# A change to a kernel

A Trainium2 kernel in raw Bass for eight cores. Each change is traced through the code before it is run; then its result is given, and at the end why.

## The inputs

From the reference program:

~~~python
kernel_name = 'mk_seq_preln_d1_jaxref_1024_e22fb6'
def setup_inputs(seed: int = 0):
    np.random.seed(seed)
    _w = jnp.asarray
    def _L0_attn_setup():
        import jax, jax.numpy as jnp
        import numpy as np
        import math
        D_MODEL, HEADS, KQ = (1024, 16, 64)
        B, S = (4, 2048)
        key = jax.random.key(seed)
        k0, k1, k2, k3, k4 = jax.random.split(key, 5)
        scale = D_MODEL ** (-0.5)
        return {'x_BSE': jax.random.normal(k0, (B, S, D_MODEL), dtype=jnp.float32), 'w_q': jax.random.normal(k1, (D_MODEL, HEADS, KQ), dtype=jnp.float32) * scale, 'w_k': jax.random.normal(k2, (D_MODEL, HEADS, KQ), dtype=jnp.float32) * scale, 'w_v': jax.random.normal(k3, (D_MODEL, HEADS, KQ), dtype=jnp.float32) * scale, 'w_o': jax.random.normal(k4, (D_MODEL, HEADS, KQ), dtype=jnp.float32) * scale}
    _L0_attn_in = _L0_attn_setup()
    def _L0_ffn_setup():
        import jax, jax.numpy as jnp
        import numpy as np
        N_HEADS = 4
        RAILS = 64
        RAIL_W = 16
        MULT = 4
        N_EMBD = RAILS * RAIL_W
        B, T = (4, 2048)
        key = jax.random.key(seed)
        k1, k2, k3, k4 = jax.random.split(key, 4)
        x = jax.random.normal(k1, (B, T, N_EMBD), dtype=jnp.float32)
        rail_maker = jax.random.normal(k2, (N_HEADS, RAILS, RAIL_W, RAIL_W), dtype=jnp.float32) * 0.02
        rail_up_proj = jax.random.normal(k3, (N_HEADS, RAILS, RAIL_W * MULT, RAIL_W), dtype=jnp.float32) * 0.02
        w_cproj = jax.random.normal(k4, (N_EMBD, N_EMBD * MULT * N_HEADS), dtype=jnp.float32) * 0.02
        return {'x': x, 'rail_maker': rail_maker, 'rail_up_proj': rail_up_proj, 'w_cproj': w_cproj}
    _L0_ffn_in = _L0_ffn_setup()
    _d = {
        "L0_attn_x_BSE": _L0_attn_in["x_BSE"],
        "L0_attn_w_q": _L0_attn_in["w_q"],
        "L0_attn_w_k": _L0_attn_in["w_k"],
        "L0_attn_w_v": _L0_attn_in["w_v"],
        "L0_attn_w_o": _L0_attn_in["w_o"],
        "L0_ffn_rail_maker": _L0_ffn_in["rail_maker"],
        "L0_ffn_rail_up_proj": _L0_ffn_in["rail_up_proj"],
        "L0_ffn_w_cproj": _L0_ffn_in["w_cproj"],
    }
    _x0 = _d["L0_attn_x_BSE"]
    _d["L0_attn_x_BSE"] = jax.random.normal(jax.random.fold_in(jax.random.key(seed), 1), (16, 2048, 1024), dtype=_x0.dtype)
    del _x0
    return _d
~~~

## The kernel

This version passes the check below. Parts that the changes do not touch are left out, as marked.

~~~python
import numpy as np
import ml_dtypes
import concourse.bass as bass
import concourse.mybir as mybir
from concourse.bass_utils import run_bass_kernel_spmd
F32 = mybir.dt.float32
BF16 = mybir.dt.bfloat16
AF = mybir.ActivationFunctionType
ALU = mybir.AluOpType
AX = mybir.AxisListType
S = 2048
E = 1024
NCH = 8
NPAIR = 8
MSHIFT = 60.0
STEPS = [(b, kt) for b in range(4) for kt in range(4 * b + 4)]
NST = len(STEPS)
NIT = NPAIR * NST
DIAG = [i for i, (b, kt) in enumerate(STEPS) if kt >= 4 * b]
BLOCK_END = {i: b for i, (b, kt) in enumerate(STEPS) if kt == 4 * b + 3}
NU = 64
UNITS = [(0, 0), (0, 1), (1, 0), (1, 1), (0, 2), (0, 3), (1, 2), (1, 3)]
UNITS += [(g, tt) for g in range(2, 16) for tt in range(4)]
FIRST = {g: UNITS.index((g, 0)) for g in range(16)}
LAST = {UNITS.index((g, 3)): g for g in range(16)}
SB = 16512
O_X = 0
O_R = (65536, 98304)
O_SL = (131072, 147456)
O_P = 163840
O_DN = 172032
O_W = 180224
O_STG = 188416
O_XC = 196608
O_MEAN = 204800
O_RS = 206848
O_CONST = 208896
UNIT_MM = {"K": 8, "Q": 8, "V": 32, "NK": 4, "NQ": 4, "NX": 1, "BC": 2, "RL": 16, "M": 8, "E": 8, "O": 8}
UNIT_COST = {"K": 4, "Q": 4, "V": 1.3, "NK": 2, "NQ": 2, "NX": 1, "BC": 1, "RL": 1, "M": 4, "E": 4, "O": 4}
def pair_units(s, p):
    names = ["K0", "Q0", "K1", "Q1", "K2", "Q2", "K3", "Q3", "V0", "NK0", "NQ0", "V1", "NX0", "V2", "V3", "BC0"]
    return [(nm[:-1], s, p, int(nm[-1])) for nm in names]
def plan(s):
    if s == 0:
        before = []
        names = ["K0", "Q0", "V0", "K1", "Q1", "K2", "Q2", "K3", "Q3", "NK0", "NQ0", "NX0"]
        for nm in names:
            before.append((nm[:-1], s, 0, int(nm[-1])))
        before.append(("BC", s, 0, 0))
    else:
        before = pair_units(s, 0)
    by_step = []
    for p in range(NPAIR - 1):
        us = pair_units(s, p + 1)
        if s == 0 and p == 0:
            us = [("V", 0, 0, i) for i in range(1, 4)] + us + [("RL", 0, 0, i) for i in range(8)]
        items = [(u, j) for u in us for j in range(UNIT_MM[u[0]])]
        total = sum(UNIT_COST[u[0]] for u, j in items)
        width = [512 - 128 * max(0, kt - 4 * b) for b, kt in STEPS]
        chunks = [[] for _ in STEPS]
        done, t, upto = 0.0, 0, width[0] / sum(width)
        for u, j in items:
            while done / total >= upto and t < NST - 1 and (j == 0 or u[0] not in ("NK", "NQ")):
                t += 1
                upto += width[t] / sum(width)
            chunks[t].append((u, j))
            done += UNIT_COST[u[0]]
        by_step += chunks
    own = [[] for _ in STEPS]
    for i in range(64):
        own[12 + i * 12 // 64].append((("O", s, 0, i // 8), i % 8))
        own[24 + i * 8 // 64].append((("O", s, 1, i // 8), i % 8))
    for i in range(32):
        own[32 + i * 8 // 32].append((("O", s, 2, i // 8), i % 8))
    own[35] += [(("M", s, 1, 0), j) for j in range(8)]
    own[38] += [(("E", s, 1, 0), j) for j in range(8)]
    by_step += own
    behind = [("O", s, 2, ec) for ec in range(4, 8)] + [("O", s, 3, ec) for ec in range(4)]
    behind += [("M", s, 1, 1)] + [("O", s, 3, ec) for ec in range(4, 8)] + [("E", s, 1, 1)]
    return before, by_step, behind
SUMS_BEFORE = {
    ("K", 0): [(k, sp, h) for sp in range(2) for h in range(2) for k in "ME"],
    ("Q", 0): [("M", 2, 0), ("E", 2, 0), ("M", 2, 1), ("E", 2, 1), ("M", 3, 0)],
    ("V", 0): [("E", 3, 0), ("M", 3, 1), ("E", 3, 1)],
}
PLAN = [plan(0), plan(1)]
UID = {}
for _s in range(2):
    _b, _st, _h = PLAN[_s]
    for _u in _b:
        UID[_u] = len(UID)
    for _c in _st:
        for _u, _j in _c:
            if _j == 0:
                UID[_u] = len(UID)
    for _u in _h:
        UID[_u] = len(UID)
NF = len(UID)
def ln_index(s, second, sp):
    return 4 * (2 * s + second) + sp - 4
FF_NORMS = [
    {0: (0, 1, 2), 2: (0, 1, 3), 8: (1, 0, 0), 14: (1, 0, 1), 20: (1, 0, 2), 26: (1, 0, 3)},
    {0: (1, 1, 2), 2: (1, 1, 3)},
]
LN_ORDER = [(s, second, sp) for s in range(2) for second in range(2) for sp in range(4)][4:]
LI = {}
for _s in range(2):
    for _k in sorted(FF_NORMS[_s]):
        LI[FF_NORMS[_s][_k]] = len(LI)
def build_program():
    nc = bass.Bass("TRN2", target_bir_lowering=False)
    xt = nc.dram_tensor("xt", [2, E, S], F32, kind="ExternalInput").ap()
    wqkv = nc.dram_tensor("wqkv", [NPAIR, 3, 128, 1024], F32, kind="ExternalInput").ap()
    wo = nc.dram_tensor("wo", [128, 8192], F32, kind="ExternalInput").ap()
    wcp = nc.dram_tensor("wcp", [16, 128, 8192], F32, kind="ExternalInput").ap()
    mkT = nc.dram_tensor("mkT", [128, 1024], F32, kind="ExternalInput").ap()
    upT = nc.dram_tensor("upT", [128, 4096], F32, kind="ExternalInput").ap()
    y = nc.dram_tensor("y", [2, E, S], F32, kind="ExternalOutput").ap()
    wcpb = nc.dram_tensor("wcpb", [16, 128, 8192], BF16, kind="Internal").ap()
    wob = nc.dram_tensor("wob", [128, 8192], BF16, kind="Internal").ap()
    railsd = nc.dram_tensor("railsd", [128, 4096], BF16, kind="Internal").ap()
# ... lines 122 to 141 left out
    def sb(name, shape, dt, off):
        return nc.alloc_sbuf_tensor_at(name, shape, dt, offset=SB + off)
    xbuf = sb("xbuf", [128, 16384], F32, O_X)
    lnt = [sb("ln1_0", [128, 16384], BF16, O_R[0]), sb("ln1_1", [128, 16384], BF16, O_R[1])]
# ... lines 146 to 155 left out
    ks = [sb("ks%d" % i, [128, 2048], BF16, O_SL[i] + 4096) for i in range(2)]
    vs = [sb("vs%d" % i, [128, 4096], BF16, O_SL[i] + 8192) for i in range(2)]
    wot = [sb("wot%d" % i, [128, 8192], BF16, O_SL[i]) for i in range(2)]
    wff = [sb("wff%d" % i, [128, 8192], BF16, O_SL[i]) for i in range(2)]
# ... lines 160 to 166 left out
    sq = {"K": sb("sqk", [128, 2048], BF16, O_XC), "Q": sb("sqq", [128, 2048], BF16, O_XC + 4096)}
# ... lines 168 to 186 left out
    psS = nc.alloc_psum_tensor("psS", [128, 2048], F32)
    psA = nc.alloc_psum_tensor("psA", [128, 1024], F32)
    psF = nc.alloc_psum_tensor("psF", [128, 1024], F32)
    def fbank(uid):
        return psF[:, 512 * (uid % 2):512 * (uid % 2) + 512]
    def cbank(n):
        b = n % 3
        return psF[:, 0:512] if b == 2 else psA[:, 512 * b:512 * b + 512]
    lbank = psF[:, 512:1024]
    from contextlib import ExitStack
    stack = ExitStack()
    def sem(name):
        return stack.enter_context(nc.semaphore(name))
# ... lines 200 to 204 left out
    rail_ld = sem("rail_ld")
# ... lines 206 to 208 left out
    w_in = {"K": sem("wk_in"), "Q": sem("wq_in"), "V": sem("wv_in")}
# ... lines 210 to 252 left out
    c_add = sem("c_add")
    def slot(s, p):
        return (s + p) % 2
    def wff_of(s, g):
        return wff[(slot(s, 7) + g) % 2]
    def ends(chunk):
        return [u for u, j in chunk if j == UNIT_MM[u[0]] - 1]
    def ln_src(key, c):
        s, second, sp = key
        if s == 1 and not second:
            return stg[c % 4][:]
        return xbuf[:, c * 2048 + sp * 512:c * 2048 + sp * 512 + 512]
    def ln_dst(key, c):
        s, second, sp = key
        t = ln2[s] if second else lnt[s]
        return t[:, c * 2048 + sp * 512:c * 2048 + sp * 512 + 512]
    def diag_index(T):
        return (T // NST) * len(DIAG) + DIAG.index(T % NST)
    def width(it):
        b, kt = STEPS[it % NST]
        return 512 - 128 * max(0, kt - 4 * b)
    def block_index(s, it):
        if 0 <= it < NIT and it % NST in BLOCK_END:
            return (s * NPAIR + it // NST) * 4 + BLOCK_END[it % NST]
        return None
    NV = 6
    def n_mean_bank(sp):
        return psS[:, 512 * sp:512 * sp + 512]
    def n_sqr_bank(sp):
        return psA[:, 512 * (sp % 2):512 * (sp % 2) + 512]
    def wait_unit_out(eng, u):
        eng.wait_ge(f_out[UID[u] % 2], UID[u] // 2 + 1)
    def wait_unit_mm(eng, u):
        eng.wait_ge(f_mm, UID[u] + 1)
    def wait_mean_mm(eng, key):
        if ("M",) + key in UID:
            wait_unit_mm(eng, ("M",) + key)
        else:
            eng.wait_ge(l_mm, 2 * LI[key] + 1)
    def wait_square_mm(eng, key):
        if ("E",) + key in UID:
            wait_unit_mm(eng, ("E",) + key)
        else:
            eng.wait_ge(l_mm, 2 * LI[key] + 2)
    def wait_var(eng, key):
        if ("E",) + key in UID:
            wait_unit_out(eng, ("E",) + key)
        else:
            eng.wait_ge(l_var, LI[key] + 1)
    def tensor(pe):
        def unit(u, j):
            kind, s, p, i = u
            uid = UID[u]
            ps = fbank(uid)
            n = s * NPAIR + p
            end = j == UNIT_MM[kind] - 1
            if j == 0:
# ... lines 310 to 319 left out
            if kind in ("K", "Q"):
                w = wk if kind == "K" else wq
                mm = pe.matmul(ps, w[:, 128 * j:128 * j + 128],
                               lnt[s][:, j * 2048 + i * 512:j * 2048 + i * 512 + 512],
                               start=(j == 0), stop=end)
            elif kind == "V":
                tt, c = divmod(j, 8)
                tok = c * 2048 + i * 512 + tt * 128
                mm = pe.matmul(ps[:, 128 * tt:128 * tt + 128], lnt[s][:, tok:tok + 128],
                               wv[:, 128 * c:128 * c + 128], start=(c == 0), stop=(c == 7))
            elif kind in ("NK", "NQ"):
                if j == 0:
                    pe.wait_ge(sq_ev, 8 * n + 7 + (kind == "NQ"))
                mm = pe.matmul(ps[32 * j:32 * j + 32, :], ind[:], sq[kind[1]][:, 512 * j:512 * j + 512],
                               start=True, stop=True, tile_position=(0, 32 * j))
            elif kind == "NX":
                pe.wait_ge(sp_ev, 2 * n + 2)
                mm = pe.matmul(ps[0:2, 0:8], grp[:, 4:6], spread[:], start=True, stop=True)
            elif kind == "BC":
                if j == 0:
                    pe.wait_ge(bd_ev, n + 1)
                mm = pe.matmul(ps[:, 4 * j:4 * j + 4], sel[:, 128 * j:128 * j + 128], bd[:, 0:4],
                               start=True, stop=True)
            elif kind == "RL":
# ... lines 344 to 346 left out
                G = 4 * i + g
                mm = pe.matmul(ps[32 * t:32 * t + 32, 128 * g:128 * g + 128],
                               mkb[32 * t:32 * t + 32, 32 * G:32 * G + 32],
                               upb[32 * t:32 * t + 32, 128 * G:128 * G + 128],
                               start=True, stop=True, tile_position=(32 * t, 32 * t))
            elif kind == "O":
                if i == 0 and j == 0:
                    pe.wait_ge(wo_in, 16 * (s + 1))
                    pe.wait_ge(avt_ev, (s * NPAIR + 7) * 4 + p + 1)
                mm = pe.matmul(ps, wot[1 - slot(s, 7)][:, 1024 * j + 128 * i:1024 * j + 128 * i + 128],
                               avt[s][:, j * 2048 + p * 512:j * 2048 + p * 512 + 512],
                               start=(j == 0), stop=end)
            else:
                k = ln_index(s, p, i)
                if kind == "M":
                    pe.wait_ge(ln_cast, 8 * k + j + 1)
                else:
                    pe.wait_ge(ln_sq, 8 * k + j + 1)
                mm = pe.matmul(ps, onesm[:], xc[:, 512 * j:512 * j + 512], start=(j == 0), stop=end)
            if end:
                mm.then_inc(f_mm, 1)
        def scores(s, it):
            p, t = divmod(it, NST)
            b, kt = STEPS[t]
            T = s * NIT + it
            w = width(it)
            sl = slot(s, p)
            if t == 0:
                wait_unit_out(pe, ("K", s, p, 3))
                wait_unit_out(pe, ("Q", s, p, 3))
            if it >= 2:
                pe.wait_ge(p_exp, T - 1)
            elif it == 0 and s == 1:
                pe.wait_ge(gelu, 2 * NU)
            for hh in range(2):
                mm = pe.matmul(
                    psS[:, (T % 2) * 1024 + 512 * hh + 512 - w:(T % 2) * 1024 + 512 * hh + 512],
                    ks[sl][64 * hh:64 * hh + 64, 128 * kt:128 * kt + 128],
                    qs[sl][64 * hh:64 * hh + 64, 512 * b + 512 - w:512 * b + 512],
                    start=True, stop=True)
            mm.then_inc(sc_mm, 1)
        def values(s, it):
            p, t = divmod(it, NST)
            b, kt = STEPS[t]
            T = s * NIT + it
            w = width(it)
            bi = (s * NPAIR + p) * 4 + b
            sl = slot(s, p)
            if s == 0 and p == 0:
                if kt == 4 * b:
                    wait_unit_out(pe, ("V", s, p, b))
            elif t == 0:
                wait_unit_out(pe, ("V", s, p, 3))
                wait_unit_out(pe, ("V", s, p, 2))
            if it == 0:
                pe.wait_ge(ones_set, 2 * (s + 1))
            if kt == 0 and bi > 0:
                pe.wait_ge(d_cp, bi)
                pe.wait_ge(n_cp, bi)
            if kt >= 4 * b:
                pe.wait_ge(p_mask, diag_index(T) + 1)
            elif it >= NIT - 2:
                pe.wait_ge(p_exp, T + 1)
            for hh in range(2):
                mm = pe.matmul(
                    psA[:, 512 * hh + 512 - w:512 * hh + 512],
                    vs[sl][:, 256 * kt + 128 * hh:256 * kt + 128 * hh + 128],
                    pt[T % 4][:, 512 * hh + 512 - w:512 * hh + 512],
                    start=(kt == 0), stop=(kt == 4 * b + 3))
            if kt == 4 * b + 3:
                mm.then_inc(av_blk, 1)
        def rail(s, u, h):
            g, tt = UNITS[u]
            G = 2 * g + h
            c = G % 8
            qn = (s * NU + u) * 2 + h
            if qn > s * 2 * NU:
                pe.wait_ge(gelu, qn)
            else:
                pe.wait_ge(p_exp, (s + 1) * NIT)
                pe.wait_ge(rail_ld, 16 * (s + 1))
# ... lines 428 to 435 left out
        def norm_sum(key, square):
            k = ln_index(*key)
            if square:
                pe.wait_ge(l_mean, LI[key] + 1)
            elif LI[key] > 0:
                pe.wait_ge(l_var, LI[key])
            for c in range(NCH):
                pe.wait_ge(ln_sq if square else ln_cast, 8 * k + c + 1)
                mm = pe.matmul(lbank, onesm[:], xc[:, 512 * c:512 * c + 512],
                               start=(c == 0), stop=(c == 7))
            mm.then_inc(l_mm, 1)
        def first_sums(kind, sp, h):
# ... lines 448 to 451 left out
            for c in range(4 * h, 4 * h + 4):
                if kind == "M":
                    mm = pe.matmul(n_mean_bank(sp), onesf[:],
                                   xbuf[:, c * 2048 + sp * 512:c * 2048 + sp * 512 + 512],
                                   start=(c == 0), stop=(c == 7))
                else:
                    if c % 2 == 0:
                        pe.wait_ge(n_sq, NCH * sp + c + 2)
                    mm = pe.matmul(n_sqr_bank(sp), onesm[:], nsq[sp % 2][:, 512 * c:512 * c + 512],
                                   start=(c == 0), stop=(c == 7))
            if h == 1:
                mm.then_inc(n_mean if kind == "M" else n_sqr, 1)
        pe.wait_ge(consts_in, 80)
        for s in range(2):
            before, by_step, behind = PLAN[s]
            if s == 1:
                pe.wait_ge(c_add, NU * NCH)
                pe.wait_ge(l_var, 6)
            else:
                pe.wait_ge(onesf_set, 1)
            for u in before:
# ... lines 473 to 477 left out
            for it in range(NIT + 2):
                if it < NIT:
                    scores(s, it)
                    for u, j in by_step[it]:
                        unit(u, j)
                if it >= 3 and STEPS[(it - 3) % NST][1] == 0:
                    values(s, it - 3)
                if it >= 2 and STEPS[(it - 2) % NST][1] != 0:
                    values(s, it - 2)
            for u in behind:
# ... lines 488 to 491 left out
                for j in range(UNIT_MM[u[0]]):
                    unit(u, j)
            pe.wait_ge(d_cp, (s + 1) * NPAIR * 4)
            pe.wait_ge(n_cp, (s + 1) * NPAIR * 4)
            for u in range(NU):
                g, tt = UNITS[u]
                if u == FIRST[g]:
                    pe.wait_ge(wff_in[(slot(s, 7) + g) % 2], 16 * (8 * s + g // 2 + 1))
                for ec in range(NCH):
                    if ec == 0 and u - 1 in FF_NORMS[s]:
# ... lines 502 to 522 left out
    def scalar(act):
        def cast(key, c):
            s, second, sp = key
            k = ln_index(*key)
            if c == 0:
                if k > 0:
                    wait_square_mm(act, LN_ORDER[k - 1])
                if second:
                    wait_unit_out(act, ("O", s, sp, 7))
                    wait_unit_out(act, ("O", s, sp, 6))
                elif s == 0:
                    act.wait_ge(x_in[sp], 32)
            act.copy(xc[:, 512 * c:512 * c + 512], ln_src(key, c)).then_inc(ln_cast, 1)
        def mean_out(key, ps, out):
            k = ln_index(*key)
            wait_mean_mm(act, key)
            if k > 0:
                act.wait_ge(ln_done, 8 * k)
            act.copy(mean[:], ps)
            act.activation(rs[:], ps, AF.Square).then_inc(out, 1)
        def rstd(key):
            k = ln_index(*key)
            wait_var(act, key)
            act.activation(rs[:], rs[:], AF.Ln, bias=crow[:, 0:1]).then_inc(ln_log, 1)
            act.wait_ge(ln_log, k + 1)
            act.activation(rs[:], rs[:], AF.Exp, scale=-0.5).then_inc(ln_rs, 1)
        def unit(u):
            kind, s, p, i = u
            uid = UID[u]
            if kind == "K":
                wait_unit_mm(act, u)
                act.copy(ks[slot(s, p)][:, 512 * i:512 * i + 512], fbank(uid)).then_inc(f_out[uid % 2], 1)
            elif kind == "M":
                mean_out((s, p, i), fbank(uid), f_out[uid % 2])
        def bound(s, p):
            n = s * NPAIR + p
            act.wait_ge(pr_ev, n + 1)
            act.activation(lpr[:], pr[:], AF.Ln).then_inc(lpr_ev, 1)
            act.wait_ge(lpr_ev, n + 1)
            act.activation(bd[:], lpr[:], AF.Exp, scale=0.5).then_inc(bd_ev, 1)
        def exps(s, it):
            p, t = divmod(it, NST)
            b, kt = STEPS[t]
            T = s * NIT + it
            w = width(it)
            n = s * NPAIR + p
            if t == 0:
                wait_unit_out(act, ("BC", s, p, 0))
            act.wait_ge(sc_mm, T + 1)
            for hh in range(2):
# ... lines 573 to 577 left out
        def den_out(bi):
            act.wait_ge(av_blk, bi + 1)
            if bi >= 2:
                act.wait_ge(avt_ev, bi - 1)
            act.copy(dt_[bi % 2][0:64, :], psA[64:128, 0:512])
            act.copy(dt_[bi % 2][64:128, :], psA[0:64, 512:1024]).then_inc(d_cp, 1)
        def gelus(s, u, h):
            qn = (s * NU + u) * 2 + h
            act.wait_ge(r_mm, qn + 1)
            if u == 1 and h == 0:
                act.wait_ge(avt_ev, (s + 1) * NPAIR * 4)
            act.activation(hT[u % 2][:, 2048 * h:2048 * h + 2048], psS[:], AF.Gelu).then_inc(gelu, 1)
        def first_squares(sp, h):
            act.wait_ge(x_in[2 * sp + h], 16)
            if sp >= 2 and h == 0:
                act.wait_ge(n_sqr, sp - 1)
            for c in range(4 * h, 4 * h + 4):
                xs = xbuf[:, c * 2048 + sp * 512:c * 2048 + sp * 512 + 512]
                act.activation(nsq[sp % 2][:, 512 * c:512 * c + 512], xs, AF.Square).then_inc(n_sq, 1)
        def first_mean(sp):
            act.wait_ge(n_mean, sp + 1)
            if sp >= 2:
                act.wait_ge(n_mul, NV * (sp - 1))
                act.wait_ge(n_mulg, (NCH - NV) * (sp - 1))
            act.activation(nrs[sp % 2][:], n_mean_bank(sp), AF.Square).then_inc(n_msq, 1)
        def first_rstd(sp):
            act.wait_ge(n_var, sp + 1)
            act.activation(nrs[sp % 2][:], nrs[sp % 2][:], AF.Ln, bias=crow[:, 0:1]).then_inc(n_log, 1)
            act.wait_ge(n_log, sp + 1)
            act.activation(nrs[sp % 2][:], nrs[sp % 2][:], AF.Exp, scale=-0.5).then_inc(n_rs, 1)
        def first_q_out(i):
            u = ("Q", 0, 0, i)
            wait_unit_mm(act, u)
            act.copy(qs[slot(0, 0)][:, 512 * i:512 * i + 512], fbank(UID[u])).then_inc(f_out[UID[u] % 2], 1)
        def first_v_out():
            u = ("V", 0, 0, 0)
            wait_unit_mm(act, u)
            vv = vs[slot(0, 0)][:, 0:1024].rearrange("p (t c) -> p t c", c=256)
            pv = fbank(UID[u]).rearrange("p (t c) -> p t c", c=128)
            act.copy(vv[:, :, 0:64], pv[:, :, 0:64])
            act.copy(vv[:, :, 192:256], pv[:, :, 64:128]).then_inc(f_out[UID[u] % 2], 1)
        act.wait_ge(crow_set, 1)
        act.copy(crow[:, 1:2], crow[:, 0:1])
# ... lines 621 to 633 left out
        first_mean(3)
        first_rstd(3)
        first_v_out()
        for i in range(1, 4):
            unit(("K", 0, 0, i))
            first_q_out(i)
        for s in range(2):
            before, by_step, behind = PLAN[s]
            for u in before:
                if u[0] == "BC":
                    bound(s, 0)
                if s == 1:
                    unit(u)
            for it in range(NIT + 2):
                p, t = divmod(it, NST)
                if it < NIT:
                    exps(s, it)
                    if p == 7 and 26 <= t < 34:
                        cast((s, 1, 0), t - 26)
                    for u in ends(by_step[it]):
                        unit(u)
                    if p < 7 and (("V", s, p + 1, 3), 0) in by_step[it]:
                        bound(s, p + 1)
                    if p == 7 and t == 39:
                        rstd((s, 1, 0))
                bi = block_index(s, it - 2)
                if bi is not None:
                    den_out(bi)
            for c in range(NCH):
                cast((s, 1, 1), c)
            for u in behind:
                unit(u)
            gelus(s, 0, 0)
            gelus(s, 0, 1)
            rstd((s, 1, 1))
            for u in range(NU):
                if u - 1 in FF_NORMS[s]:
                    mean_out(FF_NORMS[s][u - 1], lbank, l_mean)
                if u in FF_NORMS[s] and FF_NORMS[s][u][1] == 1:
                    for c in range(NCH):
                        cast(FF_NORMS[s][u], c)
                if u + 1 < NU:
                    gelus(s, u + 1, 0)
# ... lines 677 to 679 left out
    def vector(dve):
        def squares(key):
            k = ln_index(*key)
            wait_mean_mm(dve, key)
            for c in range(NCH):
                dve.tensor_mul(xc[:, 512 * c:512 * c + 512], xc[:, 512 * c:512 * c + 512],
                               xc[:, 512 * c:512 * c + 512]).then_inc(ln_sq, 1)
        def variance(key, ps, out):
            wait_square_mm(dve, key)
            if ("M",) + key in UID:
                wait_unit_out(dve, ("M",) + key)
            else:
                dve.wait_ge(l_mean, LI[key] + 1)
            dve.tensor_tensor(rs[:], ps, rs[:], ALU.subtract).then_inc(out, 1)
        def normed(key, c0, n):
            s, second, sp = key
# ... lines 696 to 699 left out
            for i in range(n + lag):
                c = c0 + i
                if i < n:
                    if s == 1 and not second:
                        m = 16 * sp + 8 + c
                        dve.wait_ge(st_in[m % 4], 16 * (m // 4 + 1))
                    if 8 * k + c >= 4:
                        dve.wait_ge(ln_done, 8 * k + c - 3)
                    dve.tensor_tensor(stg[c % 4][:], ln_src(key, c), mean[:], ALU.subtract).then_inc(ln_sub, 1)
                c -= lag
                if c >= c0:
                    dve.wait_ge(ln_sub, 8 * k + c + 1)
                    dve.tensor_tensor(ln_dst(key, c), stg[c % 4][:], rs[:], ALU.mult).then_inc(ln_done, 1)
        def unit(u):
            kind, s, p, i = u
            uid = UID[u]
            ps = fbank(uid)
            out = f_out[uid % 2]
            n = s * NPAIR + p
            if kind == "Q":
                wait_unit_mm(dve, u)
                dve.tensor_copy(qs[slot(s, p)][:, 512 * i:512 * i + 512], ps).then_inc(out, 1)
            elif kind == "V":
                wait_unit_mm(dve, u)
                vv = vs[slot(s, p)][:, 1024 * i:1024 * i + 1024].rearrange("p (t c) -> p t c", c=256)
                pv = ps.rearrange("p (t c) -> p t c", c=128)
                dve.tensor_copy(vv[:, :, 0:64], pv[:, :, 0:64])
                dve.tensor_copy(vv[:, :, 192:256], pv[:, :, 64:128]).then_inc(out, 1)
            elif kind in ("NK", "NQ"):
                q = kind == "NQ"
                wait_unit_mm(dve, u)
                dve.reduce_max(gmx[:, q:q + 1], ps, axis=AX.X).then_inc(out, 1)
                if n > 0:
                    wait_unit_mm(dve, ("NX", (n - 1) // NPAIR, (n - 1) % NPAIR, 0))
                wait_unit_out(dve, u)
                dve.tensor_scalar(spread[:, 4 * q:4 * q + 4], grp[:, 0:4], gmx[:, q:q + 1], None,
                                  ALU.mult).then_inc(sp_ev, 1)
            elif kind == "NX":
                wait_unit_mm(dve, u)
                dve.tensor_copy(nmx[:], ps[0:2, 0:8]).then_inc(out, 1)
                wait_unit_out(dve, u)
                dve.reduce_max(kmx[:], nmx[:, 0:4], axis=AX.X).then_inc(km_ev, 1)
                dve.wait_ge(km_ev, n + 1)
                dve.tensor_scalar(pr[:], nmx[:, 4:8], kmx[:, 0:1], 1e-18,
                                  ALU.mult, ALU.max).then_inc(pr_ev, 1)
            elif kind == "BC":
                wait_unit_mm(dve, u)
                dve.tensor_scalar(bias[n % 2][:], ps[:, 0:8], -0.125, MSHIFT,
                                  ALU.mult, ALU.add).then_inc(out, 1)
            elif kind == "RL":
                wait_unit_mm(dve, u)
                dve.tensor_copy(railt[:, 512 * i:512 * i + 512], ps).then_inc(out, 1)
            elif kind == "O":
                wait_unit_mm(dve, u)
                if i == 0:
                    dve.wait_ge(x_in[2 * p], 16 * (s + 1))
                    dve.wait_ge(x_in[2 * p + 1], 16 * (s + 1))
                xx = xbuf[:, i * 2048 + p * 512:i * 2048 + p * 512 + 512]
                dve.tensor_add(xx, xx, ps).then_inc(out, 1)
            elif kind == "M":
                squares((s, p, i))
            elif kind == "E":
                variance((s, p, i), ps, out)
        def mask(s, it):
            T = s * NIT + it
            w = width(it)
            dve.wait_ge(p_exp, T + 1)
            pv = pt[T % 4].ap().rearrange("p (h q) -> p h q", h=2)[:, :, 512 - w:640 - w]
            dve.tensor_tensor(pv, pv, mask2.ap().rearrange("p (h q) -> p h q", h=2),
                              ALU.mult).then_inc(p_mask, 1)
        def num_out(bi):
            dve.wait_ge(av_blk, bi + 1)
            if bi >= 2:
                dve.wait_ge(avt_ev, bi - 1)
            dve.tensor_copy(nt[bi % 2][0:64, :], psA[0:64, 0:512])
            dve.tensor_copy(nt[bi % 2][64:128, :], psA[64:128, 512:1024]).then_inc(n_cp, 1)
        def den_reciprocal(bi, r):
            if r == 0:
                dve.wait_ge(d_cp, bi + 1)
            dve.reciprocal(dt_[bi % 2][:, 128 * r:128 * r + 128],
                           dt_[bi % 2][:, 128 * r:128 * r + 128]).then_inc(d_rc, 1)
# ... lines 781 to 797 left out
                dve.tensor_tensor(lnt[0][:, c * 2048 + sp * 512:c * 2048 + sp * 512 + 512], nst[c][:],
                                  nrs[sp % 2][:], ALU.mult).then_inc(n_mul, 1)
        dve.memset(crow[:, 0:1], 1e-5).then_inc(crow_set, 1)
        dve.memset(onesf[:], 1.0 / 1024.0).then_inc(onesf_set, 1)
        dve.wait_ge(consts_in, 80)
        for sp in range(4):
            first_norm(sp)
        for s in range(2):
            before, by_step, behind = PLAN[s]
            for u in before:
                if s == 1 or u[0] not in ("Q", "V"):
                    unit(u)
            for it in range(NIT + 2):
                if it >= 1 and (it - 1) % NST in DIAG and it - 1 < NIT:
                    mask(s, it - 1)
                if it < NIT:
                    for u in ends(by_step[it]):
                        unit(u)
                bi = block_index(s, it - 2)
                if bi is not None:
                    num_out(bi)
                for r in range(4):
                    bi = block_index(s, it - 3 - r)
                    if bi is not None:
                        den_reciprocal(bi, r)
            for j, u in enumerate(behind):
                if j < 4:
                    den_reciprocal((s + 1) * NPAIR * 4 - 1, j)
                unit(u)
                if 4 <= j < 8:
                    normed((s, 1, 0), 2 * j - 8, 2)
            for u in range(NU):
                for ec in range(NCH):
                    n = (s * NU + u) * NCH + ec
                    g, tt = UNITS[u]
                    xx = xbuf[:, ec * 2048 + tt * 512:ec * 2048 + tt * 512 + 512]
                    dve.wait_ge(c_mm, n + 1)
                    dve.tensor_add(xx, xx, cbank(u * NCH + ec)).then_inc(c_add, 1)
                    if u == 0:
                        normed((s, 1, 1), ec, 1)
                    if ec == 0 and u - 1 in FF_NORMS[s]:
                        squares(FF_NORMS[s][u - 1])
                    if ec == 5 and u - 1 in FF_NORMS[s]:
                        variance(FF_NORMS[s][u - 1], lbank, l_var)
                    if u - 2 in FF_NORMS[s]:
                        normed(FF_NORMS[s][u - 2], ec, 1)
    def gpsimd(gp):
        def w_load(kind, n):
            i = ("K", "Q", "V").index(kind)
            gp.dma_start((wk, wq, wv)[i][:], wqkv[n % NPAIR, i]).then_inc(w_in[kind], 16)
        def square(u):
            kind, s, p, i = u
            n = s * NPAIR + p
            wait_unit_out(gp, u)
            if i == 0 and n > 0:
                wait_unit_mm(gp, ("N" + kind, (n - 1) // NPAIR, (n - 1) % NPAIR, 0))
            src = (ks if kind == "K" else qs)[slot(s, p)][:, 512 * i:512 * i + 512]
            gp.tensor_tensor(sq[kind][:, 512 * i:512 * i + 512], src, src, ALU.mult).then_inc(sq_ev, 1)
        def unit(u):
            kind, s, p, i = u
            if kind in ("K", "Q"):
                square(u)
            if kind in ("K", "Q", "V") and i == 3 and p < 7:
                wait_unit_mm(gp, u)
                w_load(kind, s * NPAIR + p + 1)
        def product(s, bi):
            gp.wait_ge(d_rc, 4 * bi + 4)
            gp.wait_ge(n_cp, bi + 1)
            p, b = divmod(bi - s * NPAIR * 4, 4)
            if s == 0 and p == 3 and b == 0:
                gp.wait_ge(rail_st, 16)
            gp.tensor_tensor(avt[s][:, p * 2048 + b * 512:p * 2048 + b * 512 + 512],
                             nt[bi % 2][:], dt_[bi % 2][:], ALU.mult).then_inc(avt_ev, 1)
        def staged_casts(key):
            k = ln_index(*key)
            wait_square_mm(gp, LN_ORDER[k - 1])
            for c in range(NCH):
                m = 16 * key[2] + c
                gp.wait_ge(st_in[m % 4], 16 * (m // 4 + 1))
                gp.tensor_copy(xc[:, 512 * c:512 * c + 512], stg[c % 4][:]).then_inc(ln_cast, 1)
        def first_products(sp):
            gp.wait_ge(n_rs, sp + 1)
            gp.wait_ge(n_sub, NCH * sp + NCH - NV)
            for c in range(NV, NCH):
                gp.tensor_tensor(lnt[0][:, c * 2048 + sp * 512:c * 2048 + sp * 512 + 512], nst[c][:],
                                 nrs[sp % 2][:], ALU.mult).then_inc(n_mulg, 1)
# ... lines 884 to 886 left out
        for s in range(2):
            before, by_step, behind = PLAN[s]
            for i in range(2):
                vv = vs[i].ap().rearrange("p (t c) -> p t c", c=256)
                gp.memset(vv[:, :, 64:192], 1.0).then_inc(ones_set, 1)
            if s == 0:
                first_products(0)
                first_products(1)
            for u in before:
                if s == 0 and (u[0], u[3]) == ("Q", 0):
                    first_products(2)
                if s == 0 and (u[0], u[3]) == ("K", 1):
                    first_products(3)
                unit(u)
            if s == 0:
                gp.dma_start(mkb[:], mkT).then_inc(mkup_in, 16)
                gp.dma_start(upb[:], upT).then_inc(mkup_in, 16)
            for it in range(NIT):
                p, t = divmod(it, NST)
                for u in ends(by_step[it]):
                    unit(u)
                if s == 0 and t in (6, 26):
                    i = 2 * p + (t == 26)
                    if i >= 4:
                        gp.wait_ge(wcp_st[i % 4], 16 * (i // 4))
                    gp.dma_start(wcpb[i], wcp[i]).then_inc(wcp_st[i % 4], 16)
                if s == 0 and p == 0 and t == 16:
                    gp.dma_start(wob, wo).then_inc(wob_st, 16)
                bi = block_index(s, it - 6)
                if bi is not None:
                    product(s, bi)
            product(s, (s + 1) * NPAIR * 4 - 1)
            if s == 0:
                for u in range(NU):
                    if u in FF_NORMS[s] and FF_NORMS[s][u][1] == 0:
                        staged_casts(FF_NORMS[s][u])
                gp.wait_ge(r_mm, 2 * NU)
                for kind in ("K", "Q", "V"):
                    w_load(kind, NPAIR)
                gp.wait_ge(c_mm, NU * NCH)
    def sync(sy):
        for dst, src in [(onesm, h_onesm), (mask2, h_mask), (ind, h_ind), (sel, h_sel), (grp, h_grp)]:
            sy.dma_start(dst[:], src.ap()).then_inc(consts_in, 16)
        def x_load(s, sp):
            xv = xbuf.ap().rearrange("p (c t) -> p c t", t=2048)
            xr = xt[s].rearrange("(c p) t -> p c t", p=128)
            for h in range(2):
                sy.dma_start(xv[:, 4 * h:4 * h + 4, 512 * sp:512 * sp + 512],
                             xr[:, 4 * h:4 * h + 4, 512 * sp:512 * sp + 512]).then_inc(x_in[2 * sp + h], 16)
        def stage(key, second_time, c):
            sp = key[2]
            k = ln_index(*key)
            m = 16 * sp + 8 * second_time + c
            if second_time:
                if c < 4:
                    sy.wait_ge(ln_cast, 8 * k + c + 5)
                else:
                    sy.wait_ge(ln_done, 8 * k + c - 3)
            elif c < 4:
                sy.wait_ge(ln_done, 8 * (k - 1) + c + 5)
            else:
                sy.wait_ge(ln_cast, 8 * k + c - 3)
            sy.dma_start(stg[m % 4][:], xt[1, 128 * c:128 * c + 128, 512 * sp:512 * sp + 512]
                         ).then_inc(st_in[m % 4], 16)
        def wff_load(s, g):
            sy.wait_ge(wcp_st[g % 4], 16 * (g // 4 + 1))
            sy.dma_start(wff_of(s, g)[:], wcpb[g]).then_inc(wff_in[(slot(s, 7) + g) % 2], 16)
        for sp in range(4):
            x_load(0, sp)
        for s in range(2):
            before, by_step, behind = PLAN[s]
            if s == 0:
                wait_unit_out(sy, ("RL", 0, 0, 6))
                wait_unit_out(sy, ("RL", 0, 0, 7))
                sy.dma_start(railsd, railt[:]).then_inc(rail_st, 16)
                sy.wait_ge(rail_st, 16)
            wait_unit_mm(sy, ("BC", s, 7, 0))
            sy.dma_start(rails[:], railsd).then_inc(rail_ld, 16)
            sy.wait_ge(av_blk, (s * NPAIR + 7) * 4)
            sy.wait_ge(wob_st, 16)
            sy.dma_start(wot[1 - slot(s, 7)][:], wob).then_inc(wo_in, 16)
            sy.wait_ge(av_blk, (s + 1) * NPAIR * 4)
            wff_load(s, 0)
            wait_unit_mm(sy, ("O", s, 3, 7))
            wff_load(s, 1)
            for u in range(NU):
                g, tt = UNITS[u]
                if u - 1 in LAST and LAST[u - 1] < 14:
                    sy.wait_ge(c_mm, (s * NU + u) * NCH)
                    wff_load(s, LAST[u - 1] + 2)
                if u in FF_NORMS[s] and FF_NORMS[s][u][1] == 0:
                    for c in range(8):
                        stage(FF_NORMS[s][u], 0, c)
                if u - 1 in FF_NORMS[s] and FF_NORMS[s][u - 1][1] == 0:
                    for c in range(8):
                        stage(FF_NORMS[s][u - 1], 1, c)
                if g == 15:
                    for ec in range(NCH):
                        sy.wait_ge(c_add, (s * NU + u) * NCH + ec + 1)
                        sy.dma_start(y[s, 128 * ec:128 * ec + 128, 512 * tt:512 * tt + 512],
                                     xbuf[:, ec * 2048 + tt * 512:ec * 2048 + tt * 512 + 512]
                                     ).then_inc(y_out[tt], 16)
                    if s == 0 and tt > 0:
                        sy.wait_ge(y_out[tt - 1], 128)
                        x_load(1, tt - 1)
            if s == 0:
                sy.wait_ge(y_out[3], 128)
                x_load(1, 3)
        for tt in range(4):
            sy.wait_ge(y_out[tt], 256)
    block = stack.enter_context(nc.Block())
    block.tensor(tensor)
# ... lines 999 to 1002 left out
    stack.close()
    return nc
_NC_CACHE = {}
def _get_nc():
    if "nc" not in _NC_CACHE:
        _NC_CACHE["nc"] = build_program()
    return _NC_CACHE["nc"]
def _host_layouts(w_q, w_k, w_v, w_o, rail_maker, rail_up_proj, w_cproj):
    def by_pair(w):
        w = np.asarray(w, dtype=np.float32).reshape(8, 128, 8, 128)
        return w.transpose(2, 1, 0, 3).reshape(NPAIR, 128, 1024)
    wqkv_h = np.ascontiguousarray(np.stack([by_pair(w_k), by_pair(w_q), by_pair(w_v)], axis=1))
    woT = np.asarray(w_o, dtype=np.float32).reshape(E, E).T
# ... lines 1016 to 1023 left out
    for G in range(32):
        h4, g8 = divmod(G, 8)
        for t in range(4):
# ... lines 1027 to 1031 left out
            upT_h[32 * t + 16:32 * t + 32, 128 * G + 64:128 * G + 128] = up[h4, r1].T
    return wqkv_h, wo_h, wcp_h, mkT_h, upT_h
def kernel(L0_attn_x_BSE, L0_attn_w_q, L0_attn_w_k, L0_attn_w_v, L0_attn_w_o,
           L0_ffn_rail_maker, L0_ffn_rail_up_proj, L0_ffn_w_cproj):
# ... lines 1036 to 1042 left out
    for c in range(8):
        in_maps.append({
            "xt": np.ascontiguousarray(xt_full[2 * c:2 * c + 2]),
            "wqkv": wqkv_h, "wo": wo_h, "wcp": wcp_h, "mkT": mkT_h, "upT": upT_h,
# ... lines 1047 to 1049 left out
    out = np.concatenate(shards, axis=0)
    return np.ascontiguousarray(out.transpose(0, 2, 1)).astype(np.float32)
~~~

## The check

Each version is built for the chip and then run in the instruction-level simulator with its race detector on. The run must end, and the outputs must be finite and agree with the reference within bounds. A version can fail by a data race, a semaphore race, a deadlock, NaN or inf, wrong values, a read of memory that it has not written, or a refusal by the build. The simulator fills memory that was never written with NaN and refuses most reads of bytes that still belong to an earlier tile. The race detector takes semaphore waits and drains, with what follows from them, as order. Queue order serves between TensorE's matmuls and transposes, except in the row-tile case below; on another engine it does not order a compute instruction's write after an earlier compute instruction's read, whatever the distance. It also counts as data races, when nothing orders them, two engines on one PSUM bank and 32-partition quadrant, reads included; two matmuls from different row tiles of one tiling mode into one bank and quadrant; and two Pool instructions in which different Q7 cores both read or both write the same 16 partitions, the cores being counted from each operand's start partition. A wait on an engine's compute instruction covers its earlier compute instructions. Most reads of SBUF or PSUM bytes last written under another tensor's name are refused, padding included.

## Change 1, to the kernel above

~~~diff
--- before.py
+++ after.py
@@ -36,9 +36,11 @@
 O_RS = 206848
 O_CONST = 208896
 UNIT_MM = {"K": 8, "Q": 8, "V": 32, "NK": 4, "NQ": 4, "NX": 1, "BC": 2, "RL": 16, "M": 8, "E": 8, "O": 8}
-UNIT_COST = {"K": 4, "Q": 4, "V": 1.3, "NK": 2, "NQ": 2, "NX": 1, "BC": 1, "RL": 1, "M": 4, "E": 4, "O": 4}
+UNIT_COST = {"K": 4, "Q": 4, "V": 1.3, "NK": 3, "NQ": 3, "NX": 8, "BC": 4, "RL": 1, "M": 4, "E": 4, "O": 4}
 def pair_units(s, p):
-    names = ["K0", "Q0", "K1", "Q1", "K2", "Q2", "K3", "Q3", "V0", "NK0", "NQ0", "V1", "NX0", "V2", "V3", "BC0"]
+    names = ["K0", "Q0", "K1", "Q1", "K2", "Q2", "K3", "Q3", "NK0", "V0", "NQ0", "V1", "NX0", "V2", "V3", "BC0"]
+    if p == NPAIR - 1:
+        names = ["K0", "Q0", "K1", "Q1", "K2", "Q2", "K3", "Q3", "NK0", "V0", "NQ0", "NX0", "BC0"]
     return [(nm[:-1], s, p, int(nm[-1])) for nm in names]
 def plan(s):
     if s == 0:
@@ -60,13 +62,16 @@
         chunks = [[] for _ in STEPS]
         done, t, upto = 0.0, 0, width[0] / sum(width)
         for u, j in items:
-            while done / total >= upto and t < NST - 1 and (j == 0 or u[0] not in ("NK", "NQ")):
+            last = NST - 1 if u[0] == "BC" else NST - 4
+            while (done / total >= upto or u[0] == "BC") and t < last and (j == 0 or u[0] not in ("NK", "NQ")):
                 t += 1
                 upto += width[t] / sum(width)
             chunks[t].append((u, j))
             done += UNIT_COST[u[0]]
         by_step += chunks
     own = [[] for _ in STEPS]
+    for i in range(96):
+        own[i // 8].append((("V", s, 7, 1 + i // 32), i % 32))
     for i in range(64):
         own[12 + i * 12 // 64].append((("O", s, 0, i // 8), i % 8))
         own[24 + i * 8 // 64].append((("O", s, 1, i // 8), i % 8))
@@ -84,6 +89,18 @@
     ("V", 0): [("E", 3, 0), ("M", 3, 1), ("E", 3, 1)],
 }
 PLAN = [plan(0), plan(1)]
+def after_block(p, b):
+    if p == NPAIR - 1:
+        return 3
+    return (10, 6, 3, 6)[b]
+RECIPS = {}
+PRODUCTS = {}
+for _p in range(NPAIR):
+    for _b in range(4):
+        _end = _p * NST + max(i for i, (b, kt) in enumerate(STEPS) if b == _b)
+        for _r in range(4):
+            RECIPS.setdefault(_end + after_block(_p, _b) + _r, []).append((_p, _b, _r))
+        PRODUCTS.setdefault(_end + after_block(_p, _b) + 3, []).append((_p, _b))
 UID = {}
 for _s in range(2):
     _b, _st, _h = PLAN[_s]
@@ -392,7 +409,7 @@
             w = width(it)
             bi = (s * NPAIR + p) * 4 + b
             sl = slot(s, p)
-            if s == 0 and p == 0:
+            if p == 7 or (s == 0 and p == 0):
                 if kt == 4 * b:
                     wait_unit_out(pe, ("V", s, p, b))
             elif t == 0:
@@ -652,7 +669,7 @@
                         cast((s, 1, 0), t - 26)
                     for u in ends(by_step[it]):
                         unit(u)
-                    if p < 7 and (("V", s, p + 1, 3), 0) in by_step[it]:
+                    if p < 7 and t == NST - 3:
                         bound(s, p + 1)
                     if p == 7 and t == 39:
                         rstd((s, 1, 0))
@@ -721,10 +738,9 @@
                 dve.tensor_copy(qs[slot(s, p)][:, 512 * i:512 * i + 512], ps).then_inc(out, 1)
             elif kind == "V":
                 wait_unit_mm(dve, u)
-                vv = vs[slot(s, p)][:, 1024 * i:1024 * i + 1024].rearrange("p (t c) -> p t c", c=256)
-                pv = ps.rearrange("p (t c) -> p t c", c=128)
-                dve.tensor_copy(vv[:, :, 0:64], pv[:, :, 0:64])
-                dve.tensor_copy(vv[:, :, 192:256], pv[:, :, 64:128]).then_inc(out, 1)
+                vv = vs[slot(s, p)][:, 1024 * i:1024 * i + 1024].rearrange("p (t x c) -> p t x c", x=4, c=64)
+                pv = ps.rearrange("p (t x c) -> p t x c", x=2, c=64)
+                dve.tensor_copy(vv[:, :, 0:4:3, :], pv).then_inc(out, 1)
             elif kind in ("NK", "NQ"):
                 q = kind == "NQ"
                 wait_unit_mm(dve, u)
@@ -816,10 +832,9 @@
                 bi = block_index(s, it - 2)
                 if bi is not None:
                     num_out(bi)
-                for r in range(4):
-                    bi = block_index(s, it - 3 - r)
-                    if bi is not None:
-                        den_reciprocal(bi, r)
+                for p, b, r in RECIPS.get(it, []):
+                    if (p, b) != (7, 3):
+                        den_reciprocal((s * NPAIR + p) * 4 + b, r)
             for j, u in enumerate(behind):
                 if j < 4:
                     den_reciprocal((s + 1) * NPAIR * 4 - 1, j)
@@ -912,9 +927,9 @@
                     gp.dma_start(wcpb[i], wcp[i]).then_inc(wcp_st[i % 4], 16)
                 if s == 0 and p == 0 and t == 16:
                     gp.dma_start(wob, wo).then_inc(wob_st, 16)
-                bi = block_index(s, it - 6)
-                if bi is not None:
-                    product(s, bi)
+                for p2, b2 in PRODUCTS.get(it, []):
+                    if (p2, b2) != (7, 3):
+                        product(s, (s * NPAIR + p2) * 4 + b2)
             product(s, (s + 1) * NPAIR * 4 - 1)
             if s == 0:
                 for u in range(NU):
~~~

### Trace

**Step 1. The diff, hunk by hunk.**
- `UNIT_COST`, `pair_units`: new weights. NK now precedes V0, and pair 7 loses V1, V2 and V3 from its list.
- `plan`: non-BC items stop at step `NST - 4`, BC goes to step 39, and V1 to V3 of pair 7 move into `own[0..11]`.
- `after_block`, `RECIPS`, `PRODUCTS`: new tables that decide when a block's reciprocals (`dt_`, `d_rc`) and product (`avt`, `avt_ev`) are issued.
- `values`: pair 7 waits per block on `("V", s, p, b)`.
- `scalar`: `bound` fires at `t == NST - 3`.
- `vector`, V: two copies become one strided copy into `vs`.
- `vector` and `gpsimd` loops: reciprocals and products follow the tables.

**Step 2. Placement of units.** NST is 4 + 8 + 12 + 16 = 40. Everything before BC ends by step 36, and BC climbs to 39. Can BC deadlock with `bound`? `pe.wait_ge(bd_ev, n + 1)` sits in step 39. ACT runs `bound(s, p + 1)` at t = 37, after `exps` of 37. `bound` needs `pr_ev`, which DVE produces in the NX unit at step 36 or before. No wait points forward. In s = 0, p = 0 the RL units follow BC in the list, so all eight land in step 39. DVE and PE walk the same chunk in the same order there, and sync waits for RL6 and RL7 only afterwards.

**Step 3. NK earlier.** NK waits `sq_ev >= 8n+7`. K0, Q0, K1, Q1, K2, Q2, K3 are seven squares in GpSimd's order, and Q3 is the eighth, which NQ needs. Both still come after K3 and Q3 in the list. GpSimd's squares for a step come before that step's product, so a later product cannot hold back an NK.

**Step 4. V of pair 7.** `own[i // 8]` gives V1 to steps 0–3, V2 to 4–7 and V3 to 8–11, and O begins at step 12. Is V read too early? Block 1 reads tile kt = 4 at step 8, and `values` is issued two trips later with `wait_unit_out(pe, ("V", s, p, b))`. Block 3's kt = 12 is step 36. V0 has its wait at kt = 0 of block 0. The slot written is slot(s, 7); pair 6, still finishing, uses the other. The wait for V's weights falls in the partly omitted `unit`.

**Step 5. The strided copy.** With x = 4 and c = 64, indices 0 and 3 of `0:4:3` are columns 0–63 and 192–255 of each 256, the same bytes as before. The source is 4 × 2 × 64 from one PSUM tensor, the destination is bf16 SBUF, and the shapes agree as [128, 4, 2, 64]. The partition is dim 0 alone. The single instruction carries the increment, so it covers both halves.

**Step 6. The tables, ordinary pairs.** Block ends are steps 3, 11, 23 and 39. With `(10, 6, 3, 6)` the reciprocals of pair p fall at:
- block 0: 13–16
- block 1: 17–20
- block 2: 26–29
- block 3: 45–48, which is steps 5–8 of the next pair.

Products fall at 16, 20, 29 and step 8 of the next pair. Does a reuse of `dt_`/`nt` stall? `den_out` of block 1 at step 13 waits for `avt_ev` of the previous pair's block 3, issued at step 8. Block 2 at step 25 needs block 0's product at 16. Block 3 at step 41 needs block 1's product at 20. The next block 0, at step 5 of the next pair, needs block 2's product at 29. All lie earlier, so no deadlock appears.

**Step 7. Do reciprocals stay in block order?** `product` waits `d_rc >= 4 * bi + 4`, a count. That is only right if the first 4·bi + 4 reciprocals issued are those of blocks 0 to bi. Inside pairs 0–6 they do not overlap: 5–8, 13–16, 17–20, 26–29.

**Step 8. The boundary of pairs 6 and 7.** `after_block(6, 3)` is 6. The end is 6·40 + 39 = 279, so r = 0..3 fall at 285, 286, 287, 288. `after_block(7, 0)` is 3. The end is 283, so r = 0..3 fall at 286, 287, 288, 289. The two sequences overlap by three trips. In s = 0, block 27 (p6 b3) and block 28 (p7 b0) are issued on DVE thus, starting from `d_rc` = 4·27 = 108:
- trip 285: block 27 r0, 109
- trip 286: block 27 r1, 110; block 28 r0, 111
- trip 287: block 27 r2, 112; block 28 r1, 113
- trip 288: block 27 r3, 114; block 28 r2, 115
- trip 289: block 28 r3, 116.

The product of block 27 waits `d_rc >= 112`. That count is reached when r2 of block 27 completes, with r3 two reciprocals further on.

**Step 9. Is anything else ordering r3 before the product?** The product reads all of `dt_[27 % 2]`, 512 columns. r3 rewrites `dt_[1][:, 384:512]` in place. The other wait is `n_cp >= 28`, met by `num_out(27)` at trip 281, before any of these reciprocals. Could an earlier GpSimd wait cover r3? In trips 280–288 the chunks hold only V units of pair 7, and for p = 7 `unit` on GpSimd does nothing with V. The last product before is block 26 at 240 + 29 = 269, which waits for 108. In s = 0 the `wcpb` load at t = 6 waits on `wcp_st`, counting earlier DMA completions, and no DVE reciprocal feeds those. So trip number on GpSimd does not tie it to trip 288 on DVE. The Trainium skill's architecture overview states that engines run in parallel and synchronise only through semaphores. The GpSimd read and the DVE write of those 128 columns are unordered.

**Step 10. Consequences and other places.** The mistake repeats in s = 1, where block 59 waits 240 and its r3 is number 242. Block 28's own product waits 116, which is right. From block 28 on the totals line up again: p7 b1 uses 14–17, b2 uses 26–29, and b3 is excluded in both loops and handled after them. Values could also be wrong in columns 384–511, since an unreciprocated denominator would be multiplied, but that is the same fault seen later.

**Step 11. Weighing.** The plan, the pair-7 V waits, the strided copy and the `bound` move all hold on the printed lines. The interleaving at trips 285–289 leaves a read and a write of `dt_[1]` with no order on any schedule, and no earlier stop was found. The forecast is a data race between block 27's product on GpSimd and its last reciprocal on VectorE.

Verdict before the run: it fails with a data race (chance of passing: 4 in 100).

### Result

The version failed with a data race.

~~~text
RaceCondition: Single-core race (core 0)
READ(wv_88) without proper synchronization with prior op WRITE(rails_91) that updates rail_ld to 16, but this READ only waited on rail_ld >= 0. The prior op is SDMA packets on HWDGE queue of SP (qSPDynamicHW) engines 0,1,2,3,4,5,6,7,8,9,10,11,12,13,14,15 (#14 on engine 0).
Prior Instruction I-27848 :  SP DMACopy out=[dt.bfloat16@rails_91_set:[[4096, 128], [1, 4096]]] in=[dt.bfloat16@railsd_set:[[4096, 128], [1, 4096]]] queue=qSPDynamicHW mode=Copy oob_is_err=True cce_op=AluOpType.bypass single_packet=False ant_dge_precooked=True  update:S[rail_ld]+=16
Current Instruction I-3656 :  PE Matmult out=[dt.float32@psF_set+512:[[1024, 128], [1, 128]]] in=[dt.bfloat16@wv_88_set:[[1024, 128], [1, 128]], dt.bfloat16@ln1_0_44_set+512:[[16384, 128], [1, 128]]] start_tensor_calc=True stop_tensor_calc=False tile_size=(128, 128) tile_position=(0, 0) 
~~~

## Trying a fix

PE reads `wv_88`; SP's DMA writes `rails_91` and raises `rail_ld` to 16. The two likely share bytes, their declarations being left out. The source `ln1_0` +512 and `start_tensor_calc=True` mean i=1, tt=0, c=0: V1. `sync` loads `rails` after `("BC", s, 7, 0)`, once the last reader. The change issues BC of pair 7 at step 39 of pair 6 and moves V1 to V3 into `own[0..11]`, so `wv` is still read. The load has to wait for V3's matmul, whose f_mm count also covers BC. Waiting in `sync` keeps the plan. Step 8's separate fault also remains: trips 285-288 and 286-289 interleave, and `d_rc` 112 precedes r3. Giving pair 6, block 3 a delay of 3 makes them 282-285, before block 28.

~~~diff
--- before.py
+++ after.py
@@ -91,5 +91,5 @@
 PLAN = [plan(0), plan(1)]
 def after_block(p, b):
-    if p == NPAIR - 1:
+    if p == NPAIR - 1 or (p, b) == (NPAIR - 2, 3):
         return 3
     return (10, 6, 3, 6)[b]
@@ -976,5 +976,5 @@
                 sy.dma_start(railsd, railt[:]).then_inc(rail_st, 16)
                 sy.wait_ge(rail_st, 16)
-            wait_unit_mm(sy, ("BC", s, 7, 0))
+            wait_unit_mm(sy, ("V", s, 7, 3))
             sy.dma_start(rails[:], railsd).then_inc(rail_ld, 16)
             sy.wait_ge(av_blk, (s * NPAIR + 7) * 4)
~~~

V3 is the last weight reader before the rail phase, so its f_mm count orders every `wv` read before the load in both sequences. V3 ends at step 11 and `wo_in` is first needed at step 12, so no wait points forward. Block 27's product moves to trip 285, beside its last reciprocal, with `d_rc` 112 now exact. `den_out(29)` still comes later. The left-out aliases of `mkb`, `upb` and `railt`, and the V wait lines, are the remaining risk. Chance of passing: 87 in 100.

The patched version passed the check.

The pass confirms the two hunks together; the after_block one was not tested alone, and the patched version was not run on a chip. The patch cures the fault. It gives up an earlier `rails` load and three trips of pair 6 block 3's delay. The declarations of `wv` and `rails` are left out; that they share bytes follows from the race message, which reports a read of one against a write of the other. "once the last reader" is false: BC reads `sel`; V3 was `wv`'s last reader. "last weight reader" leaves out O, which reads `wot`.

## Why change 1 failed

A wait on `f_mm` covers the matmul that it counts and the earlier ones in PE order, none later. In the original kernel BC0 closed pair 7's list, so sync's wait covered V1 to V3. On a chip the load could replace V weights under the matmuls. The Trainium skill's architecture overview calls unsynchronised access to one memory a real hazard, so harm is possible (not run).

The trace in hindsight. The outcome was right, but by another cause than the reported one: the trace never took up sync's `wait_unit_mm(sy, ("BC", s, 7, 0))` before the `rails` load. Step 11's finding that the plan holds on the printed lines is false: moving V1 to V3 past BC0 left that wait short. The per-block V waits in `values` do hold. Steps 7 to 9 recount correctly. That second fault is real in the code, though the message does not show it, and the patched version removes it as well. Step 4 checked V against `values` and the slots, but never asked what overwrites `wv` while the moved units still read it.

To carry over. When units move later in a schedule, list every wait on another engine that used a neighbouring unit's count as proof that they had finished, especially a DMA that overwrites their operands' bytes under another name. When two per-block delays differ, check that a counted semaphore still rises in block order where they meet.
